# A change to a kernel

A Trainium2 kernel in Tile. Each change is traced through the code before it is run; then its result is given, and at the end why.

## The inputs

From the reference program:

~~~python
kernel_name = 'mk_cond_seq_d1_seqx_r2_beb6f3'
def setup_inputs(seed: int=0):
    np.random.seed(seed)
    _w = jnp.asarray
    def _rec_inputs():
        import jax
        import jax.numpy as jnp
        _rk = jax.random.key(seed)
        x = 1.648e-05 + 1 * jax.random.normal(jax.random.fold_in(_rk, 1), (2, 2048, 576), jnp.float32)
        _lenS = 2048 - jax.random.randint(jax.random.fold_in(_rk, 7), (2,), 0, max(1, 2048 // 4) + 1, jnp.int32)
        _lenS2 = 2048 - jax.random.randint(jax.random.fold_in(_rk, 8), (2,), 0, max(1, 2048 // 4) + 1, jnp.int32)
        cond_1152 = 0.00914911 + 1.00357 * jax.random.normal(jax.random.fold_in(_rk, 11), (2, 576), jnp.float32)
        return (x, cond_1152)
    x, cond_1152 = _rec_inputs()
    def _L0_cond_setup():
        import jax, jax.numpy as jnp
        import numpy as np
        HID = 576
        HEADS = 16
        HD = HID // HEADS
        MLP = int(HID * 4.0)
        def _ln(x, eps, gamma=None, beta=None):
            mu = jnp.mean(x, axis=-1, keepdims=True)
            var = jnp.mean(jnp.square(x - mu), axis=-1, keepdims=True)
            y = (x - mu) / jnp.sqrt(var + eps)
            if gamma is not None:
                y = y * gamma + beta
            return y
        key = jax.random.key(seed)
        ks = jax.random.split(key, 12)
        B, N, C = (8, 512, HID)
        s = lambda k, *sh: jax.random.normal(k, sh, dtype=jnp.float32) * 0.02
        return {'x': jax.random.normal(ks[0], (B, N, C), dtype=jnp.float32), 'c': jax.random.normal(ks[1], (B, C), dtype=jnp.float32), 'w_qkv': s(ks[2], C, 3 * C), 'b_qkv': jnp.zeros((3 * C,), jnp.float32), 'w_proj': s(ks[3], C, C), 'b_proj': jnp.zeros((C,), jnp.float32), 'qn_g': jnp.ones((HD,), jnp.float32), 'qn_b': jnp.zeros((HD,), jnp.float32), 'kn_g': jnp.ones((HD,), jnp.float32), 'kn_b': jnp.zeros((HD,), jnp.float32), 'w1': s(ks[4], C, MLP), 'b1': jnp.zeros((MLP,), jnp.float32), 'w2': s(ks[5], MLP, C), 'b2': jnp.zeros((C,), jnp.float32), 'w_ada': s(ks[6], C, 6 * C), 'b_ada': jnp.zeros((6 * C,), jnp.float32)}
    _L0_cond_all = _L0_cond_setup()
    _L0_cond_in = {k: v for k, v in _L0_cond_all.items() if k in ('w_qkv', 'b_qkv', 'w_proj', 'b_proj', 'qn_g', 'qn_b', 'kn_g', 'kn_b', 'w1', 'b1', 'w2', 'b2', 'w_ada', 'b_ada')}
    del _L0_cond_all
    return {'x': x, 'cond_1152': cond_1152, 'L0_cond_w_qkv': _L0_cond_in['w_qkv'], 'L0_cond_b_qkv': _L0_cond_in['b_qkv'], 'L0_cond_w_proj': _L0_cond_in['w_proj'], 'L0_cond_b_proj': _L0_cond_in['b_proj'], 'L0_cond_qn_g': _L0_cond_in['qn_g'], 'L0_cond_qn_b': _L0_cond_in['qn_b'], 'L0_cond_kn_g': _L0_cond_in['kn_g'], 'L0_cond_kn_b': _L0_cond_in['kn_b'], 'L0_cond_w1': _L0_cond_in['w1'], 'L0_cond_b1': _L0_cond_in['b1'], 'L0_cond_w2': _L0_cond_in['w2'], 'L0_cond_b2': _L0_cond_in['b2'], 'L0_cond_w_ada': _L0_cond_in['w_ada'], 'L0_cond_b_ada': _L0_cond_in['b_ada']}
~~~

## The kernel

This version passes the check below. Parts that the changes do not touch are left out, as marked.

~~~python
from contextlib import ExitStack, contextmanager
import concourse.bass as bass
import concourse.tile as tile
from concourse import mybir
from concourse.masks import make_identity
from concourse._compat import with_exitstack
F32 = mybir.dt.float32
I32 = mybir.dt.int32
AF = mybir.ActivationFunctionType
ALU = mybir.AluOpType
AX = mybir.AxisListType
PSUM = bass.MemoryType.PSUM
P = 128
BOUND = 32.0
FULL = 4
NKC = FULL + 1
# ... lines 17 to 38 left out
):
    nc = tc.nc
    B, N, C = x.shape
    MLP = w1.shape[1]
    HD = qn_g.shape[0]
    H = C // HD
    NT = N // P
    NPAIR = H // 2
    HALF = C // 2
    BLK = 512
    NBLK = N // BLK
    TPB = BLK // P
    NF = MLP // P
# ... lines 52 to 54 left out
    const = ctx.enter_context(tc.tile_pool(name="const", bufs=1))
    dram = ctx.enter_context(tc.tile_pool(name="dram", bufs=1, space=bass.MemoryType.DRAM))
    psum = {}
    @contextmanager
    def psum_pools():
        with (
            tc.tile_pool(name="ps_s", bufs=3, space=PSUM) as psum["s"],
            tc.tile_pool(name="ps_a", bufs=1, space=PSUM) as psum["a"],
        ):
            yield
    def s_tile():
        return psum["s"].tile([P, 2, 512], F32, tag="s", name="s")
    def acc_tile():
        return psum["a"].tile([P, 2, 512], F32, tag="acc", name="acc")
    def opened(name, bufs=1, side="left"):
        stack = ExitStack()
        pool = stack.enter_context(tc.tile_pool(name=name, bufs=bufs, side=side, reuse_waits="tile"))
        return pool, stack.close
    def opened_psum(**bufs):
        stack = ExitStack()
        for n, count in bufs.items():
            psum[n] = stack.enter_context(
                tc.tile_pool(name=f"ps_{n}", bufs=count, space=PSUM, reuse_waits="tile")
            )
        return stack.close
# ... lines 80 to 85 left out
    ident = const.tile([P, P], F32, name="ident")
# ... lines 87 to 94 left out
    with tc.tile_pool(name="bound", bufs=1, side="right") as bound:
# ... lines 96 to 109 left out
    mod = const.tile([P, 4, NKC, B], F32, name="mod")
# ... lines 111 to 130 left out
        ps = s_tile()[:, 0, :PART]
# ... lines 132 to 156 left out
    def feature_rows(pool, was, bb):
        ps = ada_rows(was)
        rows = pool.tile([P, 384], F32, name="rows", bufs=1)
# ... lines 160 to 181 left out
        ps = ada_rows(was)
# ... lines 183 to 205 left out
    with psum_pools(), tc.tile_pool(name="ada", bufs=2) as ada:
# ... lines 207 to 240 left out
    b1_sb = const.tile([P, NF], F32, name="b1_sb")
# ... lines 242 to 258 left out
        ps = s_tile()
# ... lines 260 to 264 left out
    def modulated(dst, src, which, b):
        t4, t1 = transposed(*src)
        for k in range(NKC):
            nc.scalar.activation(
                dst[:, k, :],
                t4[:, k * P : (k + 1) * P] if k < FULL else t1[:, :P],
                AF.Identity,
                bias=mod[:, which, k, b : b + 1],
                scale=mod[:, which + 1, k, b : b + 1],
            )
    def whole(outs, stationary, moving, first):
        for a in range(2):
            for k in range(FULL):
                nc.tensor.matmul(
                    outs[a],
                    stationary(k, a),
                    moving(k, a),
                    start=(first and k == 0),
                    stop=(not first and k == FULL - 1),
                )
    def halved(outs, stationary, moving, first):
        for a in range(2):
            r = slice(64 * a, 64 * a + 64)
            nc.tensor.matmul(
                outs[a], stationary(FULL, a)[r], moving(FULL, a)[r], start=first, stop=not first
            )
    def two_products(outs, stationary, moving, turn):
        parts = (whole, halved) if turn % 2 == 0 else (halved, whole)
        for part in parts:
            part(outs, stationary, moving, part is parts[0])
    def attention_inputs(b, qk, vt, vv):
        with tc.tile_pool(name=f"a1_{b}", bufs=1) as a1, tc.tile_pool(name=f"a2_{b}", bufs=3) as a2:
# ... lines 297 to 303 left out
            def normed(t):
                xt = a2.tile([P, C], F32, name="xt")
                nc.sync.dma_start(out=xt, in_=x[b, t * P : (t + 1) * P, :])
                xnt = a2.tile([P, NKC, P], F32, name="xnt")
                modulated(xnt, row_norm(a2, xt), 0, b)
                return xnt
            def products(t, xnt):
                for w in range(3):
# ... lines 312 to 318 left out
                    bias = halves(bq[:, w * C : (w + 1) * C])
# ... lines 320 to 329 left out
            def head_norm(t):
                both = qk[:, :, t, :].rearrange("p w (h d) -> p w h d", d=HD)
                sums = a2.tile([P, 2, H], F32, name="sums")
# ... lines 333 to 347 left out
            xnt = normed(0)
            for t in range(NT):
                ahead = normed(t + 1) if t + 1 < NT else None
                products(t, xnt)
                head_norm(t)
                xnt = ahead
    def attention(b, qk, vt):
        with tc.tile_pool(name=f"b1_{b}", bufs=1) as b1p, tc.tile_pool(name=f"b2_{b}", bufs=2) as b2p:
# ... lines 356 to 363 left out
            def by_feature(n, p, blk, dst, g):
                st = stage[n, blk % 2]
                src = qk[:, 1 if n == "k" else 0, blk * TPB : (blk + 1) * TPB, p * 2 * HD : (p + 1) * 2 * HD]
# ... lines 367 to 385 left out
            def largest(p, step):
                t, kq = divmod(step, NBLK)
                blk, i = divmod(t, TPB)
                if i == 0 and kq == 0:
                    maxima[p, blk] = b2p.tile([P, TPB, 2, NBLK], F32, name="mx", bufs=6)
# ... lines 391 to 401 left out
            def shifted_q(p, qb):
# ... lines 403 to 406 left out
                qt = b2p.tile([P, BLK], F32, name="qs")
                by_feature("m", p, qb, qt, "q")
                return qt
            def scores(p, qt, kc):
                ps = s_tile()
                for h in range(2):
                    r = slice(64 * h, 64 * h + 64)
# ... lines 414 to 416 left out
                pt = b2p.tile([P, 2, BLK], F32, name="pt", bufs=3)
                nc.scalar.activation(pt, ps, AF.Exp, scale=SCALE)
# ... lines 419 to 429 left out
            def finish(p, qb, acc):
                ot = b2p.tile([P, BLK], F32, name="ot")
                nc.scalar.copy(ot, acc)
                tp = s_tile()[:, 0, :]
                for i in range(TPB):
                    nc.tensor.transpose(tp[:, i * P : (i + 1) * P], ot[:, i * P : (i + 1) * P], ident)
                o4 = tp.rearrange("p (t h e) -> p t h e", t=TPB, h=2)
                inv = b2p.tile([P, TPB, 2], F32, name="inv")
                nc.vector.reciprocal(inv, o4[:, :, :, HD])
                dst = qk[:, 0, qb * TPB : (qb + 1) * TPB, p * 2 * HD : (p + 1) * 2 * HD]
                nc.vector.tensor_tensor(
                    dst.rearrange("p t (h d) -> p t h d", d=HD),
                    o4[:, :, :, 0:HD],
                    inv.unsqueeze(3).to_broadcast([P, TPB, 2, HD]),
                    ALU.mult,
                )
            steps = NBLK * NT
            for i in range(2 * NBLK):
# ... lines 448 to 450 left out
            for i in range(2 * NBLK):
                prepare(1, i)
            for p in range(NPAIR):
                behind = None
                for s in range(steps):
                    qb, kc = divmod(s, NT)
# ... lines 457 to 468 left out
                    if p + 2 < NPAIR and qb == NBLK - 1 and kc % 2 == 1:
                        prepare(p + 2, kc // 2)
                values(p, *behind)
                finish(p, NBLK - 1, behind[0])
    def projection(b, qk):
        with tc.tile_pool(name=f"c1_{b}", bufs=1) as c1, tc.tile_pool(name=f"c2_{b}", bufs=3) as c2:
            wp = c1.tile([P, NKC, C], F32, name="wp")
            load_rows(wp, w_proj)
            g1, gb1 = gate_rows(c1, 0, b), gate_rows(c1, 1, b)
            def by_feature(t):
                ott = c2.tile([P, NKC, P], F32, name="ott")
                tail = c2.tile([P, 2, 64], F32, name="tail")
                nc.gpsimd.tensor_copy(
                    tail, qk[:, 0, t, 512:576].unsqueeze(1).to_broadcast([P, 2, 64])
                )
                t4, t1 = transposed(qk[:, 0, t, 0:512], tail.rearrange("p a e -> p (a e)"))
                nc.scalar.copy(ott[:, 0:4, :].rearrange("p k n -> p (k n)"), t4)
                nc.scalar.copy(ott[:, 4, :], t1[:, :P])
                return ott
            ott = by_feature(0)
            for t in range(NT):
                xt = c2.tile([P, C], F32, name="xt")
                nc.sync.dma_start(out=xt, in_=x[b, t * P : (t + 1) * P, :])
                nc.gpsimd.tensor_tensor(xt, xt, gb1, ALU.add)
                ahead = by_feature(t + 1) if t + 1 < NT else None
                ps = s_tile()
                two_products(
                    [ps[:, a, :HALF] for a in range(2)],
                    lambda k, a: ott[:, k, :],
                    lambda k, a: wp[:, k, a * HALF : (a + 1) * HALF],
# ... lines 499 to 502 left out
                nc.vector.tensor_tensor(x1, x1, xt, ALU.add)
                nc.gpsimd.dma_start(out=x1_dram[b, t * P : (t + 1) * P, :], in_=x1)
                ott = ahead
    def block_of_any():
        gains_by_partition()
        with tc.tile_pool(name="ada_later", bufs=2) as ada:
# ... lines 509 to 511 left out
        with tc.tile_pool(name="qkv", bufs=1) as qkvp:
            for b in range(B):
# ... lines 514 to 519 left out
        with tc.tile_pool(name="m1", bufs=1) as m1, tc.tile_pool(name="m2", bufs=2) as m2:
            w1_sb = m1.tile([P, NKC, MLP], F32, name="w1_sb")
            for c in range(4):
                f = slice(c * C, (c + 1) * C)
                load_rows(w1_sb[:, :, f], w1[:, f])
            w2_sb = m1.tile([P, NF, C], F32, name="w2_sb")
            for c in range(3):
                f = slice(c * NF // 3, (c + 1) * NF // 3)
# ... lines 528 to 531 left out
            ht = m1.tile([P, NF, BLK], F32, name="ht")
            g2 = [gate_rows(m1, 2, b) for b in range(B)]
            gb2 = [gate_rows(m1, 3, b) for b in range(B)]
            def block_inputs(n):
                b, blk = divmod(n, NBLK)
                x1 = m2.tile([P, TPB, C], F32, name="x1")
                nc.sync.dma_start(
                    out=x1,
                    in_=x1_dram[b, blk * BLK : (blk + 1) * BLK, :].rearrange("(t p) c -> p t c", p=P),
                )
                xnt = m2.tile([P, NKC, BLK], F32, name="xnt")
                for i in range(TPB):
                    xn = row_norm(m2, x1[:, i, :])
                    modulated(xnt[:, :, i * P : (i + 1) * P], xn, 2, b)
                    nc.gpsimd.tensor_tensor(x1[:, i, :], x1[:, i, :], gb2[b], ALU.add)
                return x1, xnt
            nxt = block_inputs(0)
            for n in range(B * NBLK):
                b, blk = divmod(n, NBLK)
                x1, xnt = nxt
                for f2 in range(NF // 2):
                    ps = s_tile()
                    two_products(
                        [ps[:, j, :] for j in range(2)],
                        lambda k, j: w1_sb[:, k, (2 * f2 + j) * P : (2 * f2 + j + 1) * P],
                        lambda k, j: xnt[:, k, :],
                        f2,
                    )
                    for j in range(2):
                        f = 2 * f2 + j
                        nc.scalar.activation(ht[:, f, :], ps[:, j, :], AF.Gelu, bias=b1_sb[:, f : f + 1])
                if n + 1 < B * NBLK:
                    nxt = block_inputs(n + 1)
                for i in range(TPB):
                    ps = s_tile()
                    for a in range(2):
                        for f in range(NF):
                            nc.tensor.matmul(
                                ps[:, a, :HALF],
                                ht[:, f, i * P : (i + 1) * P],
                                w2_sb[:, f, a * HALF : (a + 1) * HALF],
                                start=(f == 0),
                                stop=(f == NF - 1),
                            )
                    y = m2.tile([P, C], F32, name="y")
                    nc.vector.tensor_tensor(halves(y), ps[:, :, :HALF], halves(g2[b]), ALU.mult)
                    nc.vector.tensor_tensor(y, y, x1[:, i, :], ALU.add)
                    t0 = blk * BLK + i * P
                    nc.gpsimd.dma_start(out=out[b, t0 : t0 + P, :], in_=y)
    def head_rows(first):
        at = first
        while at < first + HD:
            n = min(P - at % P, first + HD - at)
            yield at // P, at % P, at - first, n
            at += n
    def block_of_small():
        xs = {}
        def token_tiles(count):
            pool, close = opened("xs", side="right")
            more = [pool.tile([P, C + 64], F32, name=f"xt{i}") for i in range(count - 1)]
            xs.update(pool=pool, tiles=[*more, x_first])
            return close
        close_xs = token_tiles(5)
        outs, close_outs = opened("outs", side="right")
        qo = outs.tile([P, NKC, N], F32, name="qo")
        kv, close_kv = opened("kv")
        kr = kv.tile([P, NQK - NKC, N], F32, name="kr")
        vt = kv.tile([P, NT * H * HV + 64 - HV], F32, name="vt")
        vv = vt[:, 0 : NT * H * HV].rearrange("p (t h e) -> p t h e", t=NT, h=H)
        kts = [kv.tile([P, N], F32, name=f"kt{i}") for i in range(2)]
        qts = [kv.tile([P, BLK], F32, name=f"qt{i}") for i in range(3)]
# ... lines 603 to 606 left out
        den_dram = dram.tile([B, NPAIR, NBLK, 2, BLK], F32, name="den_dram")
        def chunk(c, cols):
            return qo[:, c, cols] if c < NKC else kr[:, c - NKC, cols]
        def take_heads(dst, first, cols):
            for h in range(2):
                for c, row, d, n in head_rows(first + h * HD):
                    nc.sync.dma_start(
                        out=dst[64 * h + d : 64 * h + d + n, :], in_=chunk(c, cols)[row : row + n, :]
                    )
        def take_k(p, blk=None):
            cols = slice(0, N) if blk is None else slice(blk * BLK, (blk + 1) * BLK)
            take_heads(kts[p % 2][:, cols], C + p * 2 * HD, cols)
        def take_q(p, qb):
            cols = slice(qb * BLK, (qb + 1) * BLK)
            take_heads(qts[(p * NBLK + qb) % 3], p * 2 * HD, cols)
        def last_chunk(dst, w, groups, f):
            src = w[512:576, :].rearrange("p (g a f) -> p g a f", g=groups, a=2)
            for a in range(2):
                nc.sync.dma_start(out=dst[64 * a : 64 * a + 64, :, :], in_=src[:, :, a, :])
        def input_weights():
            pool, close = opened("wq")
            wq = pool.tile([P, FULL, 3 * C], F32, name="wq")
            wq4 = pool.tile([P, 3, HALF], F32, name="wq4")
            bq = pool.tile([P, 3 * C], F32, name="bq")
            last_chunk(wq4, w_qkv, 3, HALF)
            for w in range(3):
                f = slice(w * C, (w + 1) * C)
# ... lines 634 to 636 left out
            return (wq, wq4, bq), close
        def tile_loaded(src, queue):
            xt = xs["tiles"].pop(0)
            xs["tiles"].append(xt)
            queue.dma_start(out=xt[:, :C], in_=src)
            return xt
        def tile_normed(xt):
            return rows_normed(xs["pool"], xt)
        def input_rows(b, t, queue):
            return tile_normed(tile_loaded(x[b, t * P : (t + 1) * P, :], queue))
        def input_by_feature(b, rows):
            xnt = xs["pool"].tile([P, NKC, P], F32, name="xnt", bufs=2)
            modulated(xnt, rows, 0, b)
            return xnt
        def inputs(b, weights, work, xnt, loaded):
            wq, wq4, bq = weights
            normed, squares = {}, {}
            def centred(both, w0=0, w1=2):
                part = both[:, w0 * C : w1 * C]
                heads = part.rearrange("p (h d) -> p h d", d=HD)
                n = (w1 - w0) * H
                sums = work.tile([P, 2 * H], F32, name="sums", bufs=2)
                nc.vector.tensor_reduce(sums[:, :n], heads, AX.X, ALU.add)
                nc.vector.tensor_scalar_mul(sums[:, :n], sums[:, :n], 1.0 / HD)
                nc.vector.tensor_tensor(
                    heads, heads, sums[:, :n].unsqueeze(2).to_broadcast([P, n, HD]), ALU.subtract
# ... lines 663 to 665 left out
                nc.scalar.activation(squares["sq"][:, w0 * C : w1 * C], part, AF.Square)
            def head_scale(t, both, parts=((0, 2),)):
                var = work.tile([P, 2 * H], F32, name="var")
                for w0, w1 in parts:
                    nc.vector.tensor_reduce(
                        var[:, w0 * H : w1 * H],
                        squares["sq"][:, w0 * C : w1 * C].rearrange("p (h d) -> p h d", d=HD),
                        AX.X,
                        ALU.add,
                    )
                nc.scalar.activation(var, var, AF.Sqrt, bias=eps5, scale=1.0 / HD)
# ... lines 677 to 679 left out
                nc.gpsimd.tensor_tensor(
                    heads, heads, inv.unsqueeze(2).to_broadcast([P, 2 * H, HD]), ALU.mult
                )
                normed[t] = both
            def by_feature(t, parts, all_on_vector=False):
                both = normed.pop(t)
# ... lines 686 to 688 left out
                for c, ps in enumerate(parts):
                    nc.tensor.transpose(ps, both[:, c * P : (c + 1) * P], ident)
                for c, ps in [*enumerate(parts)][::-1]:
                    dst = chunk(c, slice(t * P, (t + 1) * P))
                    if c < 4 and not all_on_vector:
                        nc.scalar.activation(
                            dst, ps, AF.Identity, bias=bias_qk[:, c : c + 1], scale=gain_qk[:, c : c + 1]
                        )
                    else:
                        nc.vector.tensor_scalar(
                            dst, ps, gain_qk[:, c : c + 1], bias_qk[:, c : c + 1], ALU.mult, ALU.add
                        )
                if t % TPB == TPB - 1:
                    if t == TPB - 1:
                        take_q(0, 0)
                    take_k(0, t // TPB)
            def next_rows(t):
                return tile_normed(loaded.pop(0)) if loaded else input_rows(b, t, nc.sync)
            rows = next_rows(1)
            before = None
            for t in range(NT):
                both = work.tile([P, 2 * C], F32, name="both", bufs=3)
                for w in range(3):
                    ps = s_tile()
                    two_products(
                        [ps[:, a, :HALF] for a in range(2)],
                        lambda k, a: xnt[:, k, :],
                        lambda k, a: (
                            wq[:, k, w * C + a * HALF : w * C + (a + 1) * HALF] if k < FULL else wq4[:, w, :]
# ... lines 718 to 720 left out
                    bias = halves(bq[:, w * C : (w + 1) * C])
                    if w < 2:
                        nc.vector.tensor_tensor(
                            halves(both[:, w * C : (w + 1) * C]), ps[:, :, :HALF], bias, ALU.add
# ... lines 725 to 727 left out
                    else:
                        heads = "p a (h d) -> p a h d"
                        nc.vector.tensor_tensor(
                            vv[:, t, :, 0:HD].rearrange("p (a h) d -> p a h d", a=2),
                            ps[:, :, :HALF].rearrange(heads, d=HD),
                            bias.rearrange(heads, d=HD),
                            ALU.add,
                        )
                    if w == (1 if t % 2 == 0 else 0):
                        if t + 1 < NT:
                            ahead = input_by_feature(b, rows)
                        if t >= 2:
                            by_feature(t - 2, [s_tile(), s_tile()])
                        if t + 2 < NT:
                            rows = next_rows(t + 2)
# ... lines 743 to 748 left out
                before, xnt = both, ahead
            return lambda t, spare: by_feature(t, [spare, s_tile()], True)
        def attend(b, pool, hooks):
            def scores(p, qb, kc):
                ps = s_tile()
                for c in range(2):
                    for h in range(2):
                        r = slice(64 * h, 64 * h + 64)
                        k0 = kc * P + 64 * c
                        nc.tensor.matmul(
                            ps[64 * c : 64 * c + 64, h, :],
                            kts[p % 2][r, k0 : k0 + 64],
                            qts[(p * NBLK + qb) % 3][r, :],
# ... lines 762 to 764 left out
                pt = pool.tile([P, 2, BLK], F32, name="pt", bufs=3)
                nc.scalar.activation(pt, ps, AF.Exp, scale=SCALE)
                return pt
            def values(p, acc, pt, kc):
                for h in range(2):
                    for c in range(2):
                        r = slice(64 * c, 64 * c + 64)
# ... lines 772 to 779 left out
            def finish(p, qb, acc):
                ot = pool.tile([P, BLK], F32, name="ot", bufs=2)
                nc.vector.tensor_copy(ot, acc[:, 0, :])
                nc.vector.tensor_tensor(ot, acc[:, 1, :], ot, ALU.add)
                den = pool.tile([P, BLK], F32, name="den", bufs=2)
                for h in range(2):
                    sums = den_dram[b, p, qb, h, :]
                    nc.sync.dma_start(out=sums.unsqueeze(0), in_=ot[64 * h + HD : 64 * h + HD + 1, :])
                    nc.sync.dma_start(out=den[64 * h : 64 * h + 64, :], in_=sums.partition_broadcast(64))
                nc.vector.reciprocal(den, den)
                nc.vector.tensor_tensor(ot, ot, den, ALU.mult)
                cols = slice(qb * BLK, (qb + 1) * BLK)
                for h in range(2):
                    for c, row, d, n in head_rows((2 * p + h) * HD):
                        for r in (row,) if c < FULL else (row, row + 64):
                            nc.sync.dma_start(
                                out=qo[r : r + n, c, cols], in_=ot[64 * h + d : 64 * h + d + n, :]
                            )
            steps = [(p, qb, kc) for p in range(NPAIR) for qb in range(NBLK) for kc in range(NT)]
            behind = None
            for p, qb, kc in [*steps, (None, None, None)]:
# ... lines 801 to 803 left out
                if kc == 6 and (p, qb) != (NPAIR - 1, NBLK - 1):
                    take_q(*((p, qb + 1) if qb + 1 < NBLK else (p + 1, 0)))
# ... lines 806 to 815 left out
        def output_weights(b):
            pool, close = opened("wp", side="right")
            wp = pool.tile([P, FULL, C], F32, name="wp")
            wp4 = pool.tile([P, 1, HALF], F32, name="wp4")
            nc.sync.dma_start(out=wp, in_=w_proj[0:512, :].rearrange("(k p) f -> p k f", p=P))
            last_chunk(wp4, w_proj, 1, HALF)
            return (wp, wp4, gate_rows(pool, 0, b), gate_rows(pool, 1, b), pool), close
        def outputs(b, weights, between, scratch):
            wp, wp4, g1, gb1, pool = weights
            x1s = {}
            def residual(t):
                if t < NT:
                    x1s[t] = scratch[t % len(scratch)]
                    nc.gpsimd.dma_start(out=x1s[t], in_=x[b, t * P : (t + 1) * P, :])
            def biased(t):
                if t < NT:
                    nc.gpsimd.tensor_tensor(x1s[t], x1s[t], gb1, ALU.add)
            def evicted(ts):
                for t in ts:
                    product = pool.tile([P, C], F32, name="product", bufs=2)
                    nc.vector.tensor_tensor(halves(product), tiles[t % 4][:, :, :HALF], halves(g1), ALU.mult)
                    products.append((t, product))
            def summed():
                while products:
                    t, product = products.pop(0)
                    x1 = x1s.pop(t)
                    nc.vector.tensor_tensor(x1, x1, product, ALU.add)
# ... lines 843 to 845 left out
            def placed(t):
                for do in between.get(t, ()):
# ... lines 848 to 853 left out
            for t0 in range(0, NT, 4):
                tiles, sums = [], []
                for t in range(t0, t0 + 4):
                    if t < t0 + 2:
                        placed(t)
                    ps = s_tile()
                    tiles.append(ps)
                    sums.append((
                        [ps[:, a, :HALF] for a in range(2)],
                        lambda k, a, t=t: qo[:, k, t * P : (t + 1) * P],
                        lambda k, a: wp[:, k, a * HALF : (a + 1) * HALF] if k < FULL else wp4[:, 0, :],
                    ))
                    if t < t0 + 2:
                        whole(*sums[-1], True)
                summed()
                for i, sum_ in enumerate(sums):
                    halved(*sum_, i >= 2)
                evicted((t0, t0 + 1))
                placed(t0 + 2)
                summed()
                whole(*sums[2], False)
                evicted((t0 + 2,))
                placed(t0 + 3)
                whole(*sums[3], False)
                evicted((t0 + 3,))
            summed()
        close_psum = opened_psum(s=4)
        xnt = input_by_feature(0, (x_first[:, :512], x_first[:, 512:]))
        loaded = [tile_loaded(x[0, t * P : (t + 1) * P, :], nc.sync) for t in (1, 2)]
        weights, close_weights = input_weights()
        for b in range(B):
            work, close_work = opened("work", side="right")
            with tc.manual_schedule(engines={mybir.EngineType.DVE}):
                last_inputs = inputs(b, weights, work, xnt, loaded)
            close_weights()
            att, close_att = opened("att")
            close_psum()
            close_psum = opened_psum(a=2, s=2)
            opening = {}
            def spare_taken():
                opening["spare"] = acc_tile()
            def last_inputs_done():
                last_inputs(NT - 1, opening["spare"])
                close_work()
            def ada_opened():
                opening["ada"], opening["close"] = opened("ada_later", 2, side="right")
                opening["was"] = ada_weights(opening["ada"], GATES[0])
            def ada_gates():
                gates(opening["ada"], opening["was"], *GATES)
                opening["was"] = ada_weights(opening["ada"], LATER[0])
                opening["biases"] = feature_biases(opening["ada"], LATER[0], nc.sync)
            def ada_feature_rows():
                opening["rows"] = feature_rows(opening["ada"], opening["was"], opening["biases"])
            def ada_features():
                features(opening["rows"], LATER[1])
                opening["close"]()
            def output_opened():
                opening["wp"] = output_weights(b)
            hooks = {
                (0, 0, 0): spare_taken,
                (0, 0, 2): lambda: last_inputs(NT - 2, opening["spare"]),
                (0, 0, 5): last_inputs_done,
                (4, 0, 4): output_opened,
            }
            if b == 0:
                hooks |= {
                    (0, 2, 4): ada_opened,
                    (1, 0, 9): ada_gates,
                    (2, 0, 9): ada_feature_rows,
                    (2, 0, 12): ada_features,
                }
            attend(b, att, hooks)
            close_att()
            close_psum()
            close_psum = opened_psum(s=4)
            wp, close_wp = opening["wp"]
            if b + 1 < B:
                weights, close_weights = input_weights()
                between = {
                    9: [lambda: opening.update(rows=input_rows(b + 1, 0, nc.scalar))],
                    14: [lambda: opening.update(xnt=input_by_feature(b + 1, opening["rows"]))],
                }
                outputs(b, wp, between, [kr[:, c, a * 640 : a * 640 + C] for c in range(4) for a in range(3)])
                xnt = opening["xnt"]
# ... lines 938 to 1012 stand in the diff
                (5, part(0, 0), part(0, 1), ALU.add),
                (6, part(1, 0), part(0, 0), ALU.subtract),
                (7, part(0, 1), part(1, 1), ALU.subtract),
                (1, part(0, 0), part(1, 1), ALU.add),
            ):
                stationary[m] = hs.tile([P, HF, P], F32, name=f"as{m}")
                nc.vector.tensor_tensor(stationary[m], x_, y_, op)
            xr = []
            for t in range(2):
                xr.append(hs.tile([P, C], F32, name="xr", bufs=2))
                nc.sync.dma_start(out=xr[t], in_=x1_dram[b, t0 + t * P : t0 + (t + 1) * P, :])
                nc.gpsimd.tensor_tensor(xr[t], xr[t], gate_bias, ALU.add)
            y = [hs.tile([P, 2, HALF], F32, name="y", bufs=3) for _ in range(2)]
            c00, c01, c10, c11 = y[0][:, 0, :], y[0][:, 1, :], y[1][:, 0, :], y[1][:, 1, :]
            ms = {}
            for pair in ((3, 4), (2, 5), (6, 7), (1,)):
                ps = s_tile()
                for a, m in enumerate(pair):
                    ms[m] = ps[:, a, :HALF]
                    for f in range(HF):
                        nc.tensor.matmul(
                            ms[m], stationary[m][:, f, :], ws[m][:, f, :], start=(f == 0), stop=(f == HF - 1)
                        )
# ... lines 1036 to 1052 stand in the diff
                rows = y[t].rearrange("p a f -> p (a f)")
# ... lines 1054 to 1083 stand in the diff
        with tc.manual_schedule(engines={mybir.EngineType.PE}):
            block_of_small()
    with branch.Else():
        with psum_pools():
            block_of_any()
def kernel(**inputs):
    import numpy as _np
    import concourse.bacc as _bacc
    import concourse.tile as _tile
    from concourse import mybir as _mybir
    from concourse.bass_utils import run_bass_kernel_spmd as _run
    given = {k.removeprefix("L0_cond_"): _np.asarray(v) for k, v in inputs.items()}
    c = given["x"].shape[2]
    laid_out = {
        "x": given["x"],
        "cond_t": given["cond_1152"].T,
        **{n: given[n] for n in ("w_qkv", "b_qkv", "w_proj", "b_proj", "qn_g", "qn_b", "kn_g", "kn_b", "w1")},
        "b1_t": given["b1"].reshape(-1, 128).T,
        **{n: given[n] for n in ("w2", "b2", "w_ada", "b_ada")},
        "b_ada_t": given["b_ada"].reshape(6, c).T,
    }
    nc = _bacc.Bacc("TRN2", target_bir_lowering=False, num_devices=1)
    arrays, args = {}, []
    for name, a in laid_out.items():
        a = _np.ascontiguousarray(a)
        arrays[f"in_{name}_dram"] = a
        args.append(nc.dram_tensor(f"in_{name}_dram", a.shape, _mybir.dt.from_np(a.dtype), kind="ExternalInput").ap())
    args.append(nc.dram_tensor("out_0_dram", given["x"].shape, _mybir.dt.float32, kind="ExternalOutput").ap())
    with _tile.TileContext(nc) as tc:
        dit_block(tc, *args)
    r = _run(nc, [arrays], core_ids=[0])
    return r.results[0]["out_0_dram"]
~~~

## The check

Each version is built for the chip and then run in the instruction-level simulator with its race detector on. The run must end, and the outputs must be finite and agree with the reference within bounds. A version can fail by a data race, a semaphore race, a deadlock, NaN or inf, wrong values, a read of memory that it has not written, or a refusal by the build. The simulator fills memory that was never written with NaN and refuses most reads of bytes that still belong to an earlier tile. Tile gives a tile its slot at its first write; tiles of one tag take their slots in the order in which the code first writes them, while other ready work may be reordered; a deadlock over slots is found when the kernel is built. The race detector takes semaphore waits and drains, with what follows from them, as order. Queue order serves between TensorE's matmuls and transposes, except in the row-tile case below; on another engine it does not order a compute instruction's write after an earlier compute instruction's read, whatever the distance. It also counts as data races, when nothing orders them, two engines on one PSUM bank and 32-partition quadrant, reads included; two matmuls from different row tiles of one tiling mode into one bank and quadrant; and two Pool instructions in which different Q7 cores both read or both write the same 16 partitions, the cores being counted from each operand's start partition. A wait on an engine's compute instruction covers its earlier compute instructions. Most reads of SBUF or PSUM bytes last written under another tensor's name are refused, padding included.

## Change 1, to the kernel above

~~~diff
--- before.py
+++ after.py
@@ -938,75 +938,204 @@
                 close_wp()
         close_kv()
         HF = NF // 2
+        MH = MLP // 2
+        PAIR = 2 * P
+        NB = B * NBLK
+        NG = BLK // PAIR
+        gelus = [dram.tile([NG, P, NF, PAIR], F32, name=f"gelu{n}") for n in range(NB)]
+        mx, close_mx = opened("mx")
+        xnts = [mx.tile([P, NKC, BLK], F32, name=f"xnt{i}") for i in range(2)]
         mw, close_mw = opened("mw")
-        w1_sb = mw.tile([P, FULL, MLP], F32, name="w1_sb")
-        w14 = mw.tile([P, HF, P], F32, name="w14")
-        last_chunk(w14, w1, HF, P)
-        for c in range(4):
-            f = slice(c * C, (c + 1) * C)
-            nc.sync.dma_start(out=w1_sb[:, :, f], in_=w1[0:512, f].rearrange("(k p) f -> p k f", p=P))
-        mx, close_mx = opened("mx")
-        xnts = {}
-        hs, close_hs = opened("hs")
-        ht = hs.tile([P, NF, BLK], F32, name="ht")
+        wb = mw.tile([P, 7, 2, MH], F32, name="wb")
+        slot = {1: 0, 2: 2, 3: 3, 4: 6, 5: 4, 6: 5, 7: 1}
+        wr = [mw.tile([P, MH], F32, name=f"wr{i}") for i in range(2)]
+        for i, f in ((0, 0), (1, 1)):
+            nc.sync.dma_start(out=wr[0][64 * i : 64 * i + 64, :], in_=w1[512:576, f * MH : (f + 1) * MH])
+        nc.sync.dma_start(out=wr[1][0:64, :], in_=w1[512:576, MH:])
+        for i, (k, f) in enumerate(((0, 0), (0, 1), (1, 0), (1, 1))):
+            nc.sync.dma_start(
+                out=wb[:, i],
+                in_=w1[k * PAIR : (k + 1) * PAIR, f * MH : (f + 1) * MH].rearrange("(k p) f -> p k f", p=P),
+            )
+        weight_sums = [
+            lambda: nc.vector.tensor_tensor(wr[1][0:64, :], wr[1][0:64, :], wr[0][0:64, :], ALU.subtract),
+            lambda: nc.vector.tensor_tensor(wb[:, 4], wb[:, 1], wb[:, 0], ALU.subtract),
+            lambda: nc.vector.tensor_tensor(wb[:, 1], wb[:, 3], wb[:, 1], ALU.subtract),
+            lambda: nc.vector.tensor_tensor(wb[:, 5], wb[:, 3], wb[:, 4], ALU.subtract),
+            lambda: nc.vector.tensor_tensor(wb[:, 6], wb[:, 5], wb[:, 2], ALU.subtract),
+        ]
         def mlp_loaded(n, i, queue):
             b, blk = divmod(n, NBLK)
             t0 = blk * BLK + i * P
             return tile_loaded(x1_dram[b, t0 : t0 + P, :], queue)
-        def mlp_rows(n, i, queue):
-            return tile_normed(mlp_loaded(n, i, queue))
-        def mlp_by_feature(n, i, rows):
-            if i == 0:
-                xnts[n] = mx.tile([P, NKC, BLK], F32, name="xnt")
-            modulated(xnts[n][:, :, i * P : (i + 1) * P], rows, 2, n // NBLK)
         first, between = {}, {}
         for i in range(TPB):
-            between.setdefault(2 * i + 8, []).append(lambda i=i: mlp_by_feature(0, i, first[i]))
+            cols = slice(i * P, (i + 1) * P)
+            between.setdefault(2 * i + 8, []).append(
+                lambda i=i, cols=cols: modulated(xnts[0][:, :, cols], first[i], 2, 0)
+            )
             between.setdefault(2 * i + 5, []).append(lambda i=i: first.update({i: mlp_loaded(0, i, nc.scalar)}))
             between.setdefault(2 * i + 7, []).append(lambda i=i: first.update({i: tile_normed(first[i])}))
+        for i, t in enumerate((6, 8, 10, 12, 14)):
+            between.setdefault(t, []).append(weight_sums[i])
         in_order = tc.manual_schedule(engines={mybir.EngineType.DVE})
         in_order.__enter__()
-        room = ht.rearrange("p f n -> p (f n)")
-        outputs(B - 1, wp, between, [room[:, i * 640 : i * 640 + C] for i in range(12)])
+        scratch, close_scratch = opened("scratch")
+        outputs(B - 1, wp, between, [scratch.tile([P, C], F32, name=f"x1_{i}") for i in range(12)])
+        close_scratch()
         close_wp()
         close_outs()
         close_xs()
+        close_psum()
         close_xs = token_tiles(3)
         m2, close_m2 = opened("m2", side="right")
         ws = {m: m2.tile([P, HF, HALF], F32, name=f"ws{m}") for m in (2, 5, 3, 4, 1, 6, 7)}
+        hidden = [m2.tile([P, NF, PAIR], F32, name="hidden0")]
+        m1, close_m1 = opened("m1")
+        ss = {m: m1.tile([P, 2, PAIR], F32, name=f"s{m}") for m in (1, 2, 4)}
+        stack = ExitStack()
+        banks = stack.enter_context(tc.tile_pool(name="ps_m", bufs=1, space=PSUM, reuse_waits="tile"))
+        ps_m = [banks.tile([P, 3, 512], F32, name=f"m{i}") for i in range(2)]
+        ps_m1 = banks.tile([P, 2, PAIR], F32, name="one")
+        ps_t = banks.tile([P, 512], F32, name="t")
+        def token_sums(n):
+            a = xnts[n % 2]
+            a00, a01, a10, a11 = (a[:, 2 * k : 2 * k + 2, t * PAIR : (t + 1) * PAIR] for t in range(2) for k in range(2))
+            nc.vector.tensor_tensor(ss[1], a10, a11, ALU.add)
+            nc.vector.tensor_tensor(ss[2], ss[1], a00, ALU.subtract)
+            nc.vector.tensor_tensor(a10, a00, a10, ALU.subtract)
+            nc.vector.tensor_tensor(ss[4], a01, ss[2], ALU.subtract)
+        def sums_of(side):
+            flat = ps_m[side].rearrange("p b c -> p (b c)")
+            return {m: flat[:, i * PAIR : (i + 1) * PAIR] for i, m in enumerate((4, 2, 6, 3, 5, 7))} | {
+                1: ps_m1[:, side, :]
+            }
+        def whole_part(n, f, side, first):
+            a = xnts[n % 2]
+            t = [slice(0, PAIR), slice(PAIR, BLK)]
+            moving = {
+                1: lambda k: a[:, k, t[0]],
+                2: lambda k: a[:, 2 + k, t[0]],
+                3: lambda k: ss[4][:, k, :],
+                4: lambda k: a[:, 2 + k, t[1]],
+                5: lambda k: ss[1][:, k, :],
+                6: lambda k: ss[2][:, k, :],
+                7: lambda k: a[:, k, t[1]],
+            }
+            out_m = sums_of(side)
+            for m in (2, 4, 5, 6, 7, 3, 1):
+                for k in range(2):
+                    nc.tensor.matmul(
+                        out_m[m],
+                        wb[:, slot[m], k, f * P : (f + 1) * P],
+                        moving[m](k),
+                        start=k == 0 and (m == 1 or (first and m in (2, 5, 6))),
+                        stop=k == 1 and (m == 1 or (not first and m in (4, 7, 3))),
+                    )
+        def halved_part(n, f, side, first):
+            a = xnts[n % 2]
+            out_m = sums_of(side)
+            for m, h, w, t in ((2, 0, wr[0], 0), (7, 1, wr[0], 1), (4, 0, wr[1], 1), (3, 1, wr[0], 0)):
+                r = slice(64 * h, 64 * h + 64)
+                nc.tensor.matmul(
+                    out_m[m],
+                    w[r, f * P : (f + 1) * P],
+                    a[r, FULL, t * PAIR : (t + 1) * PAIR],
+                    start=first and m != 4,
+                    stop=not first and m != 2,
+                )
+        def gelu_stored(n, f, side):
+            cs = m1.tile([P, 5, PAIR], F32, name="cs", bufs=2)
+            flat = ps_m[side].rearrange("p b c -> p (b c)")
+            two = lambda i: flat[:, i * PAIR : (i + 2) * PAIR].rearrange("p (a c) -> p a c", a=2)
+            nc.scalar.copy(cs[:, 4, :], ps_m1[:, side, :])
+            nc.vector.tensor_tensor(
+                cs[:, 0:5:4, :], two(1), cs[:, 4:5, :].to_broadcast([P, 2, PAIR]), ALU.add
+            )
+            nc.vector.tensor_tensor(
+                cs[:, 2:4, :], two(4), cs[:, 4:5, :].to_broadcast([P, 2, PAIR]), ALU.add
+            )
+            nc.vector.tensor_tensor(cs[:, 1, :], cs[:, 3, :], flat[:, 0:PAIR], ALU.subtract)
+            nc.vector.tensor_tensor(cs[:, 2:4, :], cs[:, 2:4, :], two(3), ALU.add)
+            for i in range(2):
+                part = cs[:, 2 * i : 2 * i + 2, :]
+                g = i * HF + f
+                nc.scalar.activation(part, part, AF.Gelu, bias=b1_sb[:, g : g + 1])
+                nc.sync.dma_start(out=gelus[n][:, :, g, :].rearrange("t p c -> p t c"), in_=part)
+        def ahead(job):
+            n, f = divmod(job, HF)
+            def at(offset):
+                m, g = divmod(job - offset, HF)
+                return (m + 1, g // 2) if m + 1 < NB and g % 2 == 0 and g // 2 < TPB else None
+            if todo := at(-1):
+                rows_ahead[todo] = mlp_loaded(*todo, nc.gpsimd)
+            if todo := at(0):
+                rows_ahead[todo] = tile_normed(rows_ahead[todo])
+            for offset, chunks in ((1, range(FULL)), (2, (FULL,))):
+                if todo := at(offset):
+                    m, i = todo
+                    src, tail = rows_ahead[todo] if offset == 1 else rows_ahead.pop(todo)
+                    for k in chunks:
+                        nc.tensor.transpose(
+                            ps_t[:, k % FULL * P : (k % FULL + 1) * P],
+                            src[:, k * P : (k + 1) * P] if k < FULL else tail,
+                            ident,
+                        )
+                    for k in chunks:
+                        nc.scalar.activation(
+                            xnts[m % 2][:, k, i * P : (i + 1) * P],
+                            ps_t[:, k % FULL * P : (k % FULL + 1) * P],
+                            AF.Identity,
+                            bias=mod[:, 2, k, m // NBLK : m // NBLK + 1],
+                            scale=mod[:, 3, k, m // NBLK : m // NBLK + 1],
+                        )
         for m, k, n in ((2, 0, 0), (5, 1, 1), (3, 0, 1), (4, 1, 0)):
             quarter = w2[k * HF * P : (k + 1) * HF * P, n * HALF : (n + 1) * HALF]
             nc.sync.dma_start(out=ws[m], in_=quarter.rearrange("(f p) c -> p f c", p=P))
-        def first_product(n):
-            xnt = xnts.pop(n)
-            for g in range(0, HF, 4):
-                sums = []
-                for f2 in range(g, min(g + 4, HF)):
-                    ps = s_tile()
-                    sums.append((
-                        [ps[:, j, :] for j in range(2)],
-                        lambda k, j, f2=f2: (
-                            w1_sb[:, k, (2 * f2 + j) * P : (2 * f2 + j + 1) * P] if k < FULL else w14[:, f2, :]
-                        ),
-                        lambda k, j: xnt[:, k, :],
-                    ))
-                early, late = sums[:2], sums[2:]
-                for sum_ in early:
-                    whole(*sum_, True)
-                for i, sum_ in enumerate(sums):
-                    halved(*sum_, i >= 2)
-                for sum_ in late:
-                    whole(*sum_, False)
-                for i, (outs, _, _) in enumerate(sums):
-                    for j in range(2):
-                        f = 2 * (g + i) + j
-                        nc.scalar.activation(ht[:, f, :], outs[j], AF.Gelu, bias=b1_sb[:, f : f + 1])
-        def second_product(n, g, gate, gate_bias, early, between):
-            early(0)
-            b, blk = divmod(n, NBLK)
-            t0 = blk * BLK + 2 * g * P
+        later_sums = [
+            lambda: nc.vector.tensor_tensor(ws[6], ws[2], ws[3], ALU.add),
+            lambda: nc.vector.tensor_tensor(ws[3], ws[3], ws[5], ALU.subtract),
+            lambda: nc.vector.tensor_tensor(ws[7], ws[4], ws[5], ALU.add),
+            lambda: nc.vector.tensor_tensor(ws[4], ws[4], ws[2], ALU.subtract),
+            lambda: nc.vector.tensor_tensor(ws[1], ws[2], ws[5], ALU.add),
+        ]
+        def hidden_loaded(q):
+            n, g = divmod(q, NG)
+            nc.sync.dma_start(out=hidden[q % len(hidden)], in_=gelus[n][g])
+        rows_ahead = {}
+        rows_ahead[1, 0] = mlp_loaded(1, 0, nc.gpsimd)
+        token_sums(0)
+        for job in range(0, NB * HF, 2):
+            (n0, f0), (n1, f1) = divmod(job, HF), divmod(job + 1, HF)
+            ahead(job)
+            whole_part(n0, f0, 0, True)
+            ahead(job + 1)
+            if f1 == 0:
+                token_sums(n1)
+            halved_part(n0, f0, 0, False)
+            halved_part(n1, f1, 1, True)
+            gelu_stored(n0, f0, 0)
+            whole_part(n1, f1, 1, False)
+            if f1 == HF - 1 and n1 + 1 < NB:
+                token_sums(n1 + 1)
+            gelu_stored(n1, f1, 1)
+            if job % 4 == 2 and job > 2 * HF and later_sums:
+                later_sums.pop(0)()
+            if job == 4 * HF:
+                hidden_loaded(0)
+        stack.close()
+        for close in (close_m1, close_mw, close_mx):
+            close()
+        close_psum = opened_psum(s=4)
+        hs, close_hs = opened("hs")
+        hidden += [hs.tile([P, NF, PAIR], F32, name=f"hidden{i}") for i in (1, 2)]
+        for q in (1, 2):
+            hidden_loaded(q)
+        def second_product(q, gate, gate_bias):
+            b, t0 = divmod(q * PAIR, N)
+            ht = hidden[q % len(hidden)]
             def part(t, k):
-                return ht[:, k * HF : (k + 1) * HF, (2 * g + t) * P : (2 * g + t + 1) * P]
+                return ht[:, k * HF : (k + 1) * HF, t * P : (t + 1) * P]
             stationary = {3: part(0, 0), 4: part(1, 1)}
             for m, x_, y_, op in (
                 (2, part(1, 0), part(1, 1), ALU.add),
@@ -1036,17 +1165,16 @@
                 if pair == (3, 4):
                     nc.vector.tensor_copy(c01, ms[3])
                     nc.vector.tensor_copy(c10, ms[4])
-                    early(1)
                 elif pair == (2, 5):
                     nc.vector.tensor_tensor(c00, c10, ms[5], ALU.subtract)
                     nc.vector.tensor_tensor(c11, c01, ms[2], ALU.subtract)
                     nc.vector.tensor_tensor(c10, c10, ms[2], ALU.add)
                     nc.vector.tensor_tensor(c01, c01, ms[5], ALU.add)
-                    between(0)
                 elif pair == (6, 7):
                     nc.vector.tensor_tensor(c11, c11, ms[6], ALU.add)
                     nc.vector.tensor_tensor(c00, c00, ms[7], ALU.add)
-                    between(1)
+            if q + 3 < NB * NG:
+                hidden_loaded(q + 3)
             nc.vector.tensor_tensor(c00, ms[1], c00, ALU.add)
             nc.vector.tensor_tensor(c11, ms[1], c11, ALU.add)
             for t in range(2):
@@ -1054,30 +1182,14 @@
                 nc.vector.tensor_tensor(rows, rows, gate, ALU.mult)
                 nc.vector.tensor_tensor(rows, rows, xr[t], ALU.add)
                 nc.gpsimd.dma_start(out=out[b, t0 + t * P : t0 + (t + 1) * P, :], in_=rows)
-        def mlp_block(n, gate, gate_bias):
-            first_product(n)
-            for g in range(2):
-                rows = {}
-                def early(i):
-                    if n + 1 < B * NBLK:
-                        rows[i] = mlp_rows(n + 1, 2 * g + i, nc.sync)
-                def between(i):
-                    if n + 1 < B * NBLK:
-                        mlp_by_feature(n + 1, 2 * g + i, rows[i])
-                second_product(n, g, gate, gate_bias, early, between)
-        nc.vector.tensor_tensor(ws[6], ws[2], ws[3], ALU.add)
-        nc.vector.tensor_tensor(ws[3], ws[3], ws[5], ALU.subtract)
-        nc.vector.tensor_tensor(ws[7], ws[4], ws[5], ALU.add)
-        nc.vector.tensor_tensor(ws[4], ws[4], ws[2], ALU.subtract)
-        nc.vector.tensor_tensor(ws[1], ws[2], ws[5], ALU.add)
         for b in range(B):
             gate, gate_bias = (hs.tile([P, C], F32, name=f"gate{i}") for i in range(2))
             for i, g in enumerate((gate, gate_bias)):
                 nc.sync.dma_start(out=g, in_=gate_dram[2 + i, b, :].partition_broadcast(P))
-            for blk in range(NBLK):
-                mlp_block(b * NBLK + blk, gate, gate_bias)
+            for q in range(b * NBLK * NG, (b + 1) * NBLK * NG):
+                second_product(q, gate, gate_bias)
         in_order.__exit__(None, None, None)
-        for close in (close_psum, close_m2, close_xs, close_hs, close_mx, close_mw):
+        for close in (close_psum, close_hs, close_m2, close_xs):
             close()
     is_small = nc.values_load(small_sb[0:1, 0:1], min_val=0, max_val=1)
     with tc.If(is_small > 0) as branch:
~~~

### Trace

1. The diff, hunk by hunk. Constants: HF = 9, MH = 1152, PAIR = 256, NB = 8, NG = 2, FULL = 4.
- Hunk 1a: DRAM tiles `gelus`; `xnts[0..1]` in `mx`; `wb` [P,7,2,1152] and `wr[0..1]` in `mw`; `weight_sums` hooked into `outputs`; `scratch` pool replaces views of `ht`.
- Hunk 1b: `close_psum()` added; `hidden0`, `ss`; PSUM pool `ps_m`: `m0`, `m1` (3 banks each), `one`, `t`; `token_sums`, `whole_part`, `halved_part`, `gelu_stored`, `ahead`; a loop of 72 jobs; PSUM reopened; `hs` opened late.
- Hunks 2 and 3: `early`/`between` hooks removed; `hidden_loaded(q + 3)` added; the `ws` sums move into `later_sums`; close order changes.

2. PSUM space. 3 + 3 + 1 (`one`, 2×256×4 = 2 KiB) + 1 = 8 banks, after `close_psum()`. The count fits exactly.

3. SBUF during `outputs(B - 1, ...)`, bytes per partition. Left: `xnts` 20480, `wb` 64512, `wr` 9216, `scratch` 27648. Right: `qo` 40960, five token tiles 12800 (with `x_first`, of `const`, counted) plus `xnt` 5120, `wp` pool about 19600. About 200300, plus the rest of `const` and the tiles of `rows_normed`, whose lines are left out. The old version held `w1_sb` 36864, `w14` 4608, `xnt` 10240, `ht` 36864 and the other tiles of `hs` (five `as` tiles 23040, `xr` 4608, `y` 6912, two gates 4608) = 127744 against 121856 now, 5888 less. The Trainium skill's "SBUF — State Buffer" gives about 208 KiB (212992) usable, so some 12600 remain for unseen tiles. The total cannot be formed; refusal stays possible. In the job loop: 94208 left, `ss` 6144, `cs` 10240, `ws` 72576, `hidden0` 18432, token tiles 7680 = 209280, with `x_first` counted. That leaves about 3,600 bytes for the rest of `const` (`ident` 512, `mod` 160, `b1_sb` 72) and `rows_normed` tiles. This is tight, and cannot be settled from printed lines.

4. Algebra. `wb` slots 0..3 hold B00, B01, B10, B11. The sums give slot4 = B01−B00, slot1 = B11−B01, slot5 = B11−B01+B00, slot6 = slot5−B10; slot 4 is formed before slot 1 is overwritten. Tokens: S1 = a10+a11, S2 = S1−a00, a10 ← a00−a10, S4 = a01−S2. Products: P1 = a00·B00, P2 = a01·B10, P3 = S4·B11, P4 = a11·slot6, P5 = S1·slot4, P6 = S2·slot5, P7 = (a00−a10)·slot1. Winograd's form needs C00 = P1+P2, C10 = P1+P6+P7−P4, C01 = P1+P6+P5+P3, C11 = P1+P6+P7+P5.

5. `gelu_stored` against that. Flat order is 4, 2, 6, 3, 5, 7. `two(1)` = (P2, P6): cs0 = P2+P1, cs4 = P6+P1 = U. Then `two(4)` = (P5, P7): cs2 = P5+U, cs3 = P7+U. cs1 = cs3−P4 = C10. `two(3)` = (P3, P5): cs2 = C01, cs3 = C11. Part 0 is feature f for token halves 0, 1; part 1 is feature 9+f. The store `gelus[n][:, :, g, :]` matches, and so does `part(t, k)` over `hidden`. The first add reads cs4 broadcast while writing cs0 then cs4 in place, element for element; cs0 is finished before cs4 changes.

6. The 64-row tail, weights W0, W1 and tokens r0, r1. `wr[0]` holds W0 on rows 0–63, W1 on 64–127; `wr[1][0:64]` = W1−W0, both inputs starting in quadrant 0. P2 += W0·r0, P3 += W1·r0, P7 += W1·r1, P4 += (W1−W0)·r1. C10 gains W1r1 − (W1−W0)r1 = W0r1, C11 gains W1r1. This needs chunk FULL repeated on both partition halves: `tail` comes from `rows_normed`, left out; the 128-wide transpose into `ps_t[:, 0:128]` supposes that width. Only rows 0–63 of `wr[1]` are read, all written.

7. Written-bits. Banks: 0 holds (4, 2), 1 holds (6, 3), 2 holds (5, 7). Side 0, whole first: starts on 2, 5, 6, one per bank, each the first write there; 4, 7, 3 land on cleared bits and overwrite, then the halves accumulate with no start. Side 1, halves first: starts on 2, 7, 3; 4 follows 2 in bank 0 without start; `whole_part(first=False)` adds to 2, 4, 7, 3 and overwrites 5, 6. The Trainium skill's "PSUM — Partial Sum Buffer" names this idiom sound for disjoint columns. `one` starts afresh per side, after the other side's two matmuls are complete; clearing bits leaves data.

8. Row tiles. In `halved_part`, h = 0 writes 2 and 4 (bank 0); h = 1 writes 7 (bank 2) and 3 (bank 1). The mapping is the same on every trip and both sides use separate tiles, so no bank receives 64-row matmuls from two row tiles.

9. Engines sharing a bank. `one`: PE writes side 1 after `nc.scalar.copy` reads side 0, within one tile, which Tile's bank tracking orders. `ps_t`: four transposes, then four ACT reads, likewise. `ps_m` is read by DVE only, each instruction with one PSUM input.

10. `ahead`, first trips. job 0: `at(-1)` gives divmod(1, 9) = (0, 1), none; `at(0)` = (1, 0), preloaded; `at(1)`: divmod(−1, 9) = (−1, 8), g//2 = 4, none; `at(2)`: (−1, 7), none. job 1: loads (1,1); `at(1)` = (1,0); `at(2)` again (−1, 8), none. job 2: norm (1,1), tail of (1,0). job 3: load (1,2), transposes of (1,1). job 6: norm (1,3); job 7 transposes; job 8 tail, and `at(-1)`: divmod(9, 9) = (1, 0) loads (2,0). Tile (1,0) is normed at job 0 and its tail read at job 2, after `tile_normed` of (1,1) in the same job: two results are live. If `rows_normed` works in place on the [P, C+64] tile, as `(x_first[:, :512], x_first[:, 512:])` suggests, the three-tile rotation gives (1,0), (1,1), (1,2) distinct tiles and (1,3) reuses the first at job 5, after its last read.

11. Overwrites of `xnts` and `ss`. Pair (8, 9): `ahead(8)`, `whole_part(0, 8)`, `ahead(9)` (norm of (2,0) only), `token_sums(1)`. `ss` is rewritten after block 0's last whole part, and `xnts[1]` is complete since job 8. `halved_part(0, 8)` reads `xnts[0]` chunk 4. Writes to `xnts[0]` begin at job 10, after it. Pair (16, 17): `ahead(17)` writes the tail of (2,3); `token_sums(2)` follows `whole_part(1, 8)`. Job 18 norms, job 19 writes `xnts[1]`, whose readers ended at job 17. `token_sums` runs once per block: odd n by f1 == 0, even n by f1 == 8. For the last block m+1 < 8 stops loads.

12. Later sums and `hidden`. job % 4 == 2 and job > 18: 22, 26, 30, 34, 38, all five in the old order. `hidden_loaded(0)` at job 36, after `gelus[0]` was completed at job 8. `hidden_loaded(q + 3)` rewrites `hidden[q % 3]` before pair (1,)'s result is used, but it stands after the pair loop; stationary 3 and 4 read `ht` in the first pair, the sums earlier. t0 = q·256 mod 2048 matches block and half.

13. Pool closing. Left: mx, mw, scratch (closed), m1; closed m1, mw, mx. Right: xs, m2; closed m2, xs. Both are last-in first-out. `weight_sums` run at t = 6..14, each reached by `placed`, after their DMAs.

14. Weighing. The algebra, start flags and rotations close on printed lines. The open risk is SBUF space in step 3, resting on unseen tiles. The riskiest new access is the pair of 64-row row tiles in `halved_part`, closed by the bank order `(4, 2, 6, 3, 5, 7)`. The forecast is a pass, with a build refusal the next most likely result.

Verdict before the run: it passes the check (chance of passing: 66 in 100).

### Result

The version passed the check. It also gave the right result on a Trainium2 chip.

## Why change 1 passed

A near version failed with a data race:

~~~text
PsumBankConflict: PSUM bank conflict (core 0): PE WRITE(m0_16487) and the earlier PE WRITE(m0_16487) both use PSUM bank 0, partitions 0-31, and nothing orders them: the earlier instruction is PE instruction #10026 and engine PE is only synchronized with PE instructions through #10007. PSUM collision: two Tensor Engine matmuls from different row tiles (stationary operands at SBUF partitions 0 and 64, tiling mode 64x128) write the same PSUM bank quadrant (partitions 0-127 and 0-127) without ordering. The PE array runs different row tiles of one tiling mode concurrently; on trn2 this is NRT error 1004 (PSUM_COLLISION) at 4 or more fp32 columns per matmul and silently wrong sums at 1-2 columns.
[cut]
~~~

From that version to this one:

~~~diff
--- before.py
+++ after.py
@@ -952,6 +952,5 @@
         for i, f in ((0, 0), (1, 1)):
             nc.sync.dma_start(out=wr[0][64 * i : 64 * i + 64, :], in_=w1[512:576, f * MH : (f + 1) * MH])
-        for i, f in ((0, 1), (1, 0)):
-            nc.sync.dma_start(out=wr[1][64 * i : 64 * i + 64, :], in_=w1[512:576, f * MH : (f + 1) * MH])
+        nc.sync.dma_start(out=wr[1][0:64, :], in_=w1[512:576, MH:])
         for i, (k, f) in enumerate(((0, 0), (0, 1), (1, 0), (1, 1))):
             nc.sync.dma_start(
@@ -960,5 +959,5 @@
             )
         weight_sums = [
-            lambda: nc.vector.tensor_tensor(wr[1][64:128, :], wr[0][64:128, :], wr[1][64:128, :], ALU.subtract),
+            lambda: nc.vector.tensor_tensor(wr[1][0:64, :], wr[1][0:64, :], wr[0][0:64, :], ALU.subtract),
             lambda: nc.vector.tensor_tensor(wb[:, 4], wb[:, 1], wb[:, 0], ALU.subtract),
             lambda: nc.vector.tensor_tensor(wb[:, 1], wb[:, 3], wb[:, 1], ALU.subtract),
@@ -1037,14 +1036,13 @@
             a = xnts[n % 2]
             out_m = sums_of(side)
-            for i, (m0, m1_) in enumerate(((2, 7), (3, 4))):
-                for h, m in enumerate((m0, m1_)):
-                    r = slice(64 * h, 64 * h + 64)
-                    nc.tensor.matmul(
-                        out_m[m],
-                        wr[i][r, f * P : (f + 1) * P],
-                        a[r, FULL, h * PAIR : (h + 1) * PAIR],
-                        start=first and m in (2, 7, 3),
-                        stop=not first and m in (4, 7, 3),
-                    )
+            for m, h, w, t in ((2, 0, wr[0], 0), (7, 1, wr[0], 1), (4, 0, wr[1], 1), (3, 1, wr[0], 0)):
+                r = slice(64 * h, 64 * h + 64)
+                nc.tensor.matmul(
+                    out_m[m],
+                    w[r, f * P : (f + 1) * P],
+                    a[r, FULL, t * PAIR : (t + 1) * PAIR],
+                    start=first and m != 4,
+                    stop=not first and m != 2,
+                )
         def gelu_stored(n, f, side):
             cs = m1.tile([P, 5, PAIR], F32, name="cs", bufs=2)
~~~

The change is most exposed in `halved_part`, where four 64-row matmuls use stationary operands at SBUF partitions 0 and 64. The Trainium skill's "PSUM — Partial Sum Buffer" states that different row tiles may not write one bank at the same time and that software must keep them apart; the message says the same.

`sums_of` lays the products out as `(4, 2, 6, 3, 5, 7)`, 256 fp32 columns each, so 4 and 2 share the first bank of `m0`, 6 and 3 the second, 5 and 7 the third.

The near version looped over `((2, 7), (3, 4))` with `h` as the position in the pair. Product 2 came from rows 0–63 and product 4 from rows 64–127, both into the first bank. That fits "PSUM bank 0" and "partitions 0 and 64" on `m0_16487`. The message does not name the products, so 2 and 4 is the likely pair; no other bank gets two of the four.

The passing version lists `(2, 0, wr[0], 0)` and `(4, 0, wr[1], 1)`, so the first bank sees one row tile, while 7 and 3 take `h` = 1 in banks of their own. For this, the difference W1−W0 is formed in `wr[1][0:64, :]`. The chip run gave the right result.

The trace in hindsight. Step 8 decided it: it mapped `h` to banks and found 2 and 4 both on rows 0–63.

Step 10 has one loose word, not a false value: for job 1 it writes "`at(2)` again (−1, 8)", whereas the earlier `at(2)` gave (−1, 7); the value (−1, 8) and "none" are right, matching job 0's `at(1)`. Step 11 is wrong for block 0 in "even n by f1 == 8": `token_sums(0)` is called before the loop, and `f1 == HF - 1` serves only blocks 2, 4 and 6; each block still gets its sums once.

Steps 3, 6 and 10 rested on left-out lines (`const`, `rows_normed`). The result settles them: SBUF fits, chunk `FULL` is repeated on both partition halves, and the three-tile rotation holds.

To carry over. When several accumulators are packed two to a PSUM bank and some are fed by 64-row matmuls, list for each bank the start partition of every such stationary operand, and confirm that a bank and quadrant gets one row tile of one tiling mode unless a wait or an explicit drain stands between.
